# Transformer layer: attention, two layer norms, block-quantised linear, over four batches

A Trainium2 kernel in raw Bass, and a series of changes to it. Each change is traced through the code, then its result is given.

The kernel runs four batches of 1024 tokens through 16-head attention, an output projection, a residual and norm, a linear layer on block-quantised activations, and a second residual and norm. Queries and keys are split into bf16 parts on VectorE and GpSimd, saved to DRAM and reloaded as stacked rows in `q_stack` and `k_stack`. TensorE alternates units that feed the row maximum with units that feed the exponential, over a ring of three two-bank PSUM slots, with a spare unit for projections. VectorE takes maxima and runs most of the tail, ScalarE exponentiates and copies out of PSUM, GpSimd does subtractions and rounding, and the sync queue issues the DMAs. Each engine has its own instruction stream, and hand-counted semaphores such as `parts_v`, `parts_g`, `tail_v` and `tail_g` order every shared buffer.

## The inputs

The reference program's inputs, by name, type and shape:

~~~text
L0_attn_x: float32 [4, 1024, 128]
L0_attn_Wq: float32 [128, 128]
L0_attn_bq: float32 [128]
L0_attn_Wk: float32 [128, 128]
L0_attn_bk: float32 [128]
L0_attn_Wv: float32 [128, 128]
L0_attn_bv: float32 [128]
L0_attn_Wo: float32 [128, 128]
L0_attn_bo: float32 [128]
L0_ffn_weight: float32 [128, 128]
L0_ffn_bias: float32 [128]
L0_ffn_delta_w: float32 [128, 4]
L0_ffn_delta_act: float32 [1]
~~~

## The kernel

This version passes the check below. Parts that the changes do not touch are left out, as marked.

~~~python
import math
from contextlib import ExitStack
import concourse.bass as bass
from concourse import mybir
F32 = mybir.dt.float32
BF16 = mybir.dt.bfloat16
I32 = mybir.dt.int32
ALU = mybir.AluOpType
ACT = mybir.ActivationFunctionType
AX = mybir.AxisListType
B, L, D = 4, 1024, 128
HEADS, HD = 16, 8
SLOTS = 4
HPS = HEADS // SLOTS
HALF = L // 2
KT = L // 128
HALVES = 2 * SLOTS
TOTAL_HALVES = B * HALVES
PAIRS = 16
TERMS = [(0, 0), (0, 1), (0, 2), (1, 0), (1, 1), (2, 0)]
PROD_ROWS = HD * len(TERMS)
BIAS_ROWS = 3
SHIFT_ROWS = 2
MAX_K = PROD_ROWS + BIAS_ROWS
EXP_K = MAX_K + SHIFT_ROWS
ODD = 64
VW = 32
BLK = 32
NBLK = D // BLK
FP4_MAX = 6.0
TINY = 1e-30
EPS = 1e-5
EXPONENT = 0x7F800000
ROUND = 1.5 * 2.0 ** 23 * 0.5
QSCALE = 1.0 / math.sqrt(HD)
V_TAIL = ["sums_inverted", "attended", "residual1", "stats1", "moments1", "normed1", "amax", "amax_kept", "power", "scale",
          "inverse", "factor", "clipped", "exponents", "rounder", "residual2", "stats2", "moments2", "normed2"]
G_TAIL = ["x_biased", "var1", "rstd1", "z", "normed1_biased", "rounded_up", "rounded", "quantised", "var2", "rstd2"]
def v_tail(tb, step):
    return tb * len(V_TAIL) + V_TAIL.index(step) + 1
def g_tail(tb, step):
    return tb * len(G_TAIL) + G_TAIL.index(step) + 1
def max_slot(k):
    return (2 * k + (k >= 8)) % 3
def exp_slot(k):
    return (2 * k + 1 + (k >= 8)) % 3
OTHER_SLOT = 16 % 3
def layer(nc, x, Wq, bq, Wk, bk, Wv, bv, Wo, bo, Wf, bf_, dw, da, key_rows, one_rows, ident_f, ident_b, out):
    q_rows = nc.dram_tensor("query_rows", (B, PROD_ROWS, HEADS, L), BF16, kind="Internal").ap()
    k_rows = nc.dram_tensor("key_rows_scratch", (B, PROD_ROWS, HEADS, L), BF16, kind="Internal").ap()
    shift_dram = nc.dram_tensor("shift_scratch", (TOTAL_HALVES, 32, 128), BF16, kind="Internal").ap()
    heads_dram = nc.dram_tensor("head_outputs", (B, SLOTS, 128, L), F32, kind="Internal").ap()
    ctx = ExitStack()
    with ctx:
        def sb(name, shape, dt=F32):
            return ctx.enter_context(nc.sbuf_tensor(name, shape, dt))
        def sem(name):
            return ctx.enter_context(nc.semaphore(name))
# ... lines 59 to 107 left out
        psum = ctx.enter_context(nc.psum_tensor("psum", [128, 8, 512], F32))
        head_sum = psum[:, 6:8, :]
        def ring(s):
            return psum[:, 2 * s:2 * s + 2, :]
        w_loaded = sem("w_loaded")
        consts_loaded = sem("consts_loaded")
        x_loaded = sem("x_loaded")
        stack_loaded = [sem(f"stack_loaded{i}") for i in range(SLOTS)]
        stack_consts = sem("stack_consts")
        q_saved, k_saved = sem("q_saved"), sem("k_saved")
        shift_saved = sem("shift_saved")
        shift_loaded = [sem(f"shift_loaded{i}") for i in range(2)]
        heads_saved = [sem(f"heads_saved{i}") for i in range(2)]
        heads_loaded = sem("heads_loaded")
        x_res_loaded = sem("x_res_loaded")
        res_free = sem("res_free")
        max_ready, max_taken = sem("max_ready"), sem("max_taken")
        scores_ready, probs_ready = sem("scores_ready"), sem("probs_ready")
        pv_done, heads_copied = sem("pv_done"), sem("heads_copied")
        shift_hi, shift_lo, shift_trn = sem("shift_hi"), sem("shift_lo"), sem("shift_trn")
        v_staged = sem("v_staged")
        xT_ready, xT_copied = sem("xT_ready"), sem("xT_copied")
        q_ready, q_copied, k_ready, k_copied = sem("q_ready"), sem("q_copied"), sem("k_ready"), sem("k_copied")
        v_ready, v_copied = sem("v_ready"), sem("v_copied")
        parts_v, parts_g = sem("parts_v"), sem("parts_g")
# ... lines 133 to 136 left out
        W_LOADS, CONST_LOADS = 16 * 5, 16 * 9
        def has_max(h):
            return h + 2 < TOTAL_HALVES
        block = ctx.enter_context(nc.Block())
        @block.sync
        def _(sp):
            def load_x(nb):
                if not (isinstance(nb, int) and nb == 0):
                    sp.wait_ge(xT_ready, nb)
                sp.dma_start(x_in[:, :, :], x[nb, :, :].rearrange("(t p) d -> p t d", p=128)).then_inc(x_loaded, 16)
            def save_parts(nb, rows, parts, done, count):
                sp.wait_ge(parts_g, nb * 4 + count)
                for t, term in enumerate(TERMS):
                    part = term[0] if rows is q_rows else term[1]
                    sp.dma_start(rows[nb, HD * t:HD * (t + 1), :, :].rearrange("d h t -> h d t"),
                                 parts[:, part, :]).then_inc(done, 16)
            def load_stack(nb, slot):
                if not (isinstance(nb, int) and nb == 0):
                    sp.wait_ge(scores_ready, (nb - 1) * HALVES * PAIRS + (2 * slot + 2) * PAIRS)
                sp.wait_ge(q_saved, (nb + 1) * 16 * len(TERMS))
                sp.wait_ge(k_saved, (nb + 1) * 16 * len(TERMS))
                hs = slice(HPS * slot, HPS * (slot + 1))
                for n, row in enumerate((0, ODD)):
                    sp.dma_start(q_stack[row:row + PROD_ROWS, slot, :, :], q_rows[nb, :, hs, :])\
                      .then_inc(stack_loaded[slot], 16)
                    sp.dma_start(k_stack[row:row + PROD_ROWS, slot, :, :],
                                 k_rows[nb, :, hs, n * HALF:(n + 1) * HALF]).then_inc(stack_loaded[slot], 16)
            def place_shift(b, h):
                H = b * HALVES + h
                slot, qh = h // 2, h % 2
                sp.wait_ge(shift_trn, H + 1)
                sp.dma_start(shift_dram[H, :, :].rearrange("c (g r) -> g c r", g=4), shift_turned[:, :])\
                  .then_inc(shift_saved, 16)
                sp.wait_ge(shift_saved, 16 * (H + 1))
                src = shift_dram[H, :, :].rearrange("(s h t) q -> s h (t q)", s=2, h=HPS)
                for row in (MAX_K, ODD + MAX_K):
                    sp.dma_start(q_stack[row:row + SHIFT_ROWS, slot, :, qh * HALF:(qh + 1) * HALF], src)\
                      .then_inc(shift_loaded[h % 2], 16)
            def save_heads(b, h):
                sp.wait_ge(heads_copied, b * HALVES + h + 1)
                sp.dma_start(heads_dram[b, h // 2, :, (h % 2) * HALF:(h % 2 + 1) * HALF], heads_sb[:, h % 2, :])\
                  .then_inc(heads_saved[h % 2], 16)
            def load_residual(tb):
                if not (isinstance(tb, int) and tb == 0):
                    sp.wait_ge(max_taken, (tb + 1) * HALVES * PAIRS)
                sp.dma_start(x_res[:, :, :], x[tb, :, :].rearrange("(t p) d -> p t d", p=128))\
                  .then_inc(x_res_loaded, 16)
            def load_heads(tb):
                for p in range(2):
                    sp.wait_ge(heads_saved[p], 16 * SLOTS * (tb + 1))
                if not (isinstance(tb, int) and tb == 0):
                    sp.wait_ge(scores_ready, (tb + 1) * HALVES * PAIRS)
                rows = heads_dram[tb, :, :, :].rearrange("s (h r) t -> (s h) r t", r=VW)
                sp.dma_start(denom[:, :], rows[:, HD:2 * HD, :]).then_inc(heads_loaded, 16)
                sp.dma_start(numer[:, :], rows[:, 0:HD, :]).then_inc(heads_loaded, 16)
            def store_out(tb):
                sp.wait_ge(tail_v, v_tail(tb, "normed2"))
                sp.dma_start(out[tb, :, :].rearrange("(t p) d -> p t d", p=128), res[:, :, :])\
                  .then_inc(res_free, 16)
            load_x(0)
            sp.dma_start(idf[:, :], ident_f).then_inc(w_loaded, 16)
            for n, w in enumerate((Wq, Wk, Wv, Wo)):
                sp.dma_start(w_in[:, n, :], w).then_inc(w_loaded, 16)
            sp.dma_start(bias_cols[:, 0:1], bq.rearrange("(p o) -> p o", o=1)).then_inc(consts_loaded, 16)
            sp.dma_start(bias_cols[:, 1:2], bk.rearrange("(p o) -> p o", o=1)).then_inc(consts_loaded, 16)
            sp.dma_start(wf, Wf).then_inc(consts_loaded, 16)
            sp.dma_start(deltas[:, 0:NBLK], dw).then_inc(consts_loaded, 16)
            sp.dma_start(deltas[:, NBLK:NBLK + 1], da.partition_broadcast(128)).then_inc(consts_loaded, 16)
# ... lines 205 to 207 left out
            for n, row in enumerate((0, ODD)):
                sp.dma_start(q_stack[row + PROD_ROWS:row + MAX_K, :, :, :], one_rows).then_inc(stack_consts, 16)
                sp.dma_start(k_stack[row + PROD_ROWS:row + EXP_K, :, :, :],
                             key_rows[:, :, :, n * HALF:(n + 1) * HALF].rearrange("r s h t -> r (s h) t"))\
                  .then_inc(stack_consts, 16)
            save_parts(0, q_rows, q_parts, q_saved, 2)
            save_parts(0, k_rows, k_parts, k_saved, 4)
# ... lines 215 to 244 left out
                        store_out(tb)
            batch_row(0, True, False)
            with sp.Fori(1, B - 1) as b:
                batch_row(b, False, False)
            batch_row(B - 1, False, True)
            save_heads(B - 1, HALVES - 1)
            load_residual(B - 1)
            load_heads(B - 1)
            store_out(B - 1)
            sp.wait_ge(res_free, 16 * (B + 1))
        @block.tensor
        def _(pe):
            def scores_unit(dst, stat, mov, rows):
                for n, row in enumerate((0, ODD)):
                    mm = nc.tensor.matmul(dst[:, n, :], stat(row, row + rows), mov(row, row + rows),
                                          start=True, stop=True)
                return mm
            def max_unit(h, k, s):
                slot, head, qt = h // 2, k // 4, k % 4
                q0 = (h % 2) * HALF + qt * 128
                scores_unit(ring(s), lambda a, z: q_stack[a:z, slot, head, q0:q0 + 128],
                            lambda a, z: k_stack[a:z, slot, head, :], MAX_K).then_inc(max_ready, 1)
            def exp_unit(h, k, s):
                slot, qh, tp, head = h // 2, h % 2, k // 4, k % 4
                scores_unit(ring(s), lambda a, z: k_stack[a:z, slot, head, tp * 128:(tp + 1) * 128],
                            lambda a, z: q_stack[a:z, slot, head, qh * HALF:(qh + 1) * HALF], EXP_K)\
                    .then_inc(scores_ready, 1)
            def weigh_values(b, h, kt):
                H = b * HALVES + h
                slot = h // 2
                pe.wait_ge(probs_ready, H * PAIRS + 4 * (kt // 2) + 4)
                if kt == 0:
                    if h % 2 == 0:
                        pe.wait_ge(v_staged, b * SLOTS + slot + 1)
                    if not (isinstance(H, int) and H < 2):
                        pe.wait_ge(heads_copied, H - 1)
# ... lines 281 to 286 left out
            def turn_x(nb, s):
                pe.wait_ge(x_loaded, 16 * (nb + 1))
                for t in range(KT):
                    mm = nc.tensor.transpose(ring(s)[:, t // 4, (t % 4) * 128:(t % 4 + 1) * 128],
                                             x_in[:, t, :], idf[:, :])
                mm.then_inc(xT_ready, 1)
            def project(nb, s, w, ready):
                pe.wait_ge(xT_copied, nb + 1)
                for n in range(2):
                    mm = nc.tensor.matmul(ring(s)[:, n, :], wT[:, w, :], xT[:, n * 512:(n + 1) * 512],
                                          start=True, stop=True)
                mm.then_inc(ready, 1)
            def project_values(nb, s):
                pe.wait_ge(xT_copied, nb + 1)
                for t in range(KT):
                    mm = nc.tensor.matmul(ring(s)[:, t // 4, (t % 4) * 128:(t % 4 + 1) * 128],
                                          xT[:, t * 128:(t + 1) * 128], wT[:, 2, :], start=True, stop=True)
                mm.then_inc(v_ready, 1)
            def project_out(tb, s):
                pe.wait_ge(tail_v, v_tail(tb, "attended"))
                for t in range(KT):
                    mm = nc.tensor.matmul(ring(s)[:, t // 4, (t % 4) * 128:(t % 4 + 1) * 128],
                                          numer[:, t * 128:(t + 1) * 128], wT[:, 3, :], start=True, stop=True)
                mm.then_inc(o_ready, 1)
            def turn_quantised(tb, s):
                pe.wait_ge(tail_g, g_tail(tb, "quantised"))
                dst = ring(s)[:, 0, :].bitcast(BF16)
                for t in range(KT):
                    mm = nc.tensor.transpose(dst[:, t * 128:(t + 1) * 128], xq[:, t, :], idb[:, :])
                mm.then_inc(xqT_ready, 1)
            def linear(tb, s):
                pe.wait_ge(xqT_copied, tb + 1)
                for t in range(KT):
                    for n in range(3):
                        mm = nc.tensor.matmul(ring(s)[:, t // 4, (t % 4) * 128:(t % 4 + 1) * 128],
                                              xqT[:, t * 128:(t + 1) * 128], wf_parts[:, n, :],
                                              start=(n == 0), stop=(n == 2))
                mm.then_inc(f_ready, 1)
            pe.wait_ge(w_loaded, W_LOADS)
            turn_x(0, 0)
            for n in range(4):
                mm = nc.tensor.transpose(psum[:, 6, n * 128:(n + 1) * 128], w_in[:, n, :], idf[:, :])
            mm.then_inc(prep_w, 1)
            pe.wait_ge(prep_v, 1)
            project(0, 1, 0, q_ready)
            project(0, 2, 1, k_ready)
            project_values(0, 0)
            pe.wait_ge(prep_wf, 1)
            nc.tensor.transpose(psum[:, 7, 0:128], wf_z, idf[:, :]).then_inc(prep_w, 1)
            pe.wait_ge(stack_consts, 16 * 4)
            pe.wait_ge(stack_loaded[0], 16 * 4)
            for m in range(2 * PAIRS):
                if m == 0:
                    pe.wait_ge(v_copied, 1)
                elif m == 1:
                    pe.wait_ge(q_copied, 1)
                elif m == 2:
                    pe.wait_ge(k_copied, 1)
                else:
                    pe.wait_ge(max_taken, m - 2)
                max_unit(m // PAIRS, m % PAIRS, m % 3)
            def batch_row(b, first, last):
                nb, tb = b + 1, b - 1
                for h in range(HALVES):
                    H = b * HALVES + h
                    with_max = not last or h + 2 < HALVES
                    mb, mh = (b, h + 2) if h + 2 < HALVES else (nb, h + 2 - HALVES)
                    other = [not last, not last, not last, not first, not last, False, not first, not first][h]
                    for k in range(PAIRS):
                        g = H * PAIRS + k
                        if with_max:
                            if k == 0 and mh % 2 == 0:
                                pe.wait_ge(stack_loaded[mh // 2], (mb + 1) * 16 * 4)
                            if first and h == 0 and k < 2:
                                pe.wait_ge(max_taken, 2 * PAIRS - 1)
                            elif k == 8:
                                pe.wait_ge(max_taken, g + 2 * PAIRS)
                            else:
                                pe.wait_ge(probs_ready, g - 1)
                            if k == 9 and other:
                                wait_other(b, h)
                            max_unit(mh, k, max_slot(k))
                        if k == 0:
                            pe.wait_ge(shift_loaded[h % 2], 32 * ((b * HALVES + h) // 2 + 1)
                                       if isinstance(b, int) else 32 * (b * SLOTS + h // 2 + 1))
                        if k == 8:
                            pe.wait_ge(probs_ready, g)
                        elif with_max:
                            pe.wait_ge(max_taken, g + 2 * PAIRS)
                        else:
                            if k == 0:
                                pe.wait_ge(max_taken, TOTAL_HALVES * PAIRS)
                            pe.wait_ge(probs_ready, g - 2)
                            if k == 10 and other:
# ... lines 381 to 406 left out
            def wait_other(b, h):
                nb, tb = b + 1, b - 1
                if h == 0:
                    pe.wait_ge(xT_copied, nb + 1)
                if h == 1:
                    pe.wait_ge(q_copied, nb + 1)
                if h == 2:
                    pe.wait_ge(k_copied, nb + 1)
                if h == 3:
                    pe.wait_ge(tail_v, v_tail(tb, "residual1"))
                if h == 4:
                    pe.wait_ge(v_copied, nb + 1)
                if h == 6:
                    pe.wait_ge(xqT_copied, tb + 1)
                if h == 7:
                    pe.wait_ge(tail_v, v_tail(tb, "residual2"))
# ... lines 423 to 426 left out
            for kt in (KT - 2, KT - 1):
                weigh_values(B - 1, HALVES - 1, kt)
            pe.wait_ge(probs_ready, TOTAL_HALVES * PAIRS)
            project_out(B - 1, 0)
            turn_quantised(B - 1, 1)
            linear(B - 1, 2)
        @block.scalar
        def _(act):
            def flat(t):
                return t.rearrange("p a b -> p (a b)")
            def copy_xT(nb, s):
                act.wait_ge(xT_ready, nb + 1)
                if not (isinstance(nb, int) and nb == 0):
                    act.wait_ge(v_ready, nb)
                nc.scalar.activation(xT[:, :], flat(ring(s)), ACT.Identity).then_inc(xT_copied, 1)
            def copy_q(nb, s):
                act.wait_ge(q_ready, nb + 1)
                if not (isinstance(nb, int) and nb == 0):
                    act.wait_ge(parts_g, 4 * nb)
                nc.scalar.activation(q_full[:, :], flat(ring(s)), ACT.Identity,
                                     bias=bias_cols[:, 2:3], scale=QSCALE).then_inc(q_copied, 1)
            def copy_k(nb, s):
                act.wait_ge(k_ready, nb + 1)
                if not (isinstance(nb, int) and nb == 0):
                    act.wait_ge(parts_g, 4 * nb)
                nc.scalar.activation(k_full[:, :].rearrange("p (e t r) -> p e t r", e=2, r=128),
                                     flat(ring(s)).rearrange("p (t e r) -> p e t r", e=2, r=128),
                                     ACT.Identity, bias=bias_cols[:, 1:2]).then_inc(k_copied, 1)
            def copy_v(nb, s):
                act.wait_ge(v_ready, nb + 1)
                if not (isinstance(nb, int) and nb == 0):
                    act.wait_ge(v_staged, nb * SLOTS)
                nc.scalar.activation(flat(v_full[:, :, :]), flat(ring(s)), ACT.Identity).then_inc(v_copied, 1)
            def copy_xqT(tb, s):
                act.wait_ge(xqT_ready, tb + 1)
                nc.scalar.activation(xqT[:, :], ring(s)[:, 0, :].bitcast(BF16), ACT.Identity).then_inc(xqT_copied, 1)
            def copy_heads(b, h):
                H = b * HALVES + h
                act.wait_ge(pv_done, (H + 1) * KT)
                if not (isinstance(H, int) and H < 2):
                    act.wait_ge(heads_saved[h % 2], 16 * (b * SLOTS + h // 2))
                nc.scalar.activation(heads_sb[:, h % 2, :], head_sum[:, h % 2, :], ACT.Identity)\
                    .then_inc(heads_copied, 1)
            act.wait_ge(consts_loaded, CONST_LOADS)
            nc.scalar.activation(tanhs[:, :], deltas[:, :], ACT.Tanh, scale=4.0).then_inc(prep_act, 1)
            act.wait_ge(prep_act, 1)
            nc.scalar.activation(tweak[:, :], tanhs[:, :], ACT.Exp, scale=0.5 * math.log(2.0)).then_inc(prep_act, 1)
            nc.scalar.activation(bias_cols[:, 2:3], bias_cols[:, 0:1], ACT.Identity, scale=QSCALE)\
                .then_inc(prep_act, 1)
            copy_xT(0, 0)
            act.wait_ge(prep_act, 3)
            copy_q(0, 1)
            copy_k(0, 2)
            copy_v(0, 0)
            def batch_row(b, first, last):
                nb, tb = b + 1, b - 1
                for h in range(HALVES):
                    H = b * HALVES + h
                    for k in range(PAIRS):
                        act.wait_ge(scores_ready, H * PAIRS + k + 1)
                        if not (first and h == 0):
                            act.wait_ge(pv_done, (H - 1) * KT + 2 * (k // 4) + 2)
                        nc.scalar.activation(flat(probs[:, k, :, :]), flat(ring(exp_slot(k))), ACT.Exp)\
                            .then_inc(probs_ready, 1)
# ... lines 491 to 512 left out
        def _(dve):
            def flat(t):
                return t.rearrange("p a b -> p (a b)")
            def blocks(t):
                return t[:, :, :].rearrange("p t (n e) -> p (t n) e", e=BLK)
            def take_max(mb, mh, k, s):
                Hm = mb * HALVES + mh
                dve.wait_ge(max_ready, Hm * PAIRS + k + 1)
                if k == 0 and not (isinstance(Hm, int) and Hm < 2):
                    dve.wait_ge(shift_lo, Hm - 1)
                nc.vector.tensor_reduce(neg_max[:, mh % 2, k:k + 1], flat(ring(s)), op=ALU.max, axis=AX.X,
                                        negate=True).then_inc(max_taken, 1)
            def shift_high(b, h):
                H = b * HALVES + h
                dve.wait_ge(max_taken, (H + 1) * PAIRS)
                if not (isinstance(H, int) and H == 0):
                    dve.wait_ge(shift_trn, H)
                nc.vector.tensor_copy(shift_parts[:, 0:16], neg_max[:, h % 2, :]).then_inc(shift_hi, 1)
            def shift_turn(b, h):
                H = b * HALVES + h
                dve.wait_ge(shift_lo, H + 1)
                if not (isinstance(H, int) and H == 0):
                    dve.wait_ge(shift_saved, 16 * H)
                nc.vector.transpose(shift_turned[:, :], shift_parts[:, :]).then_inc(shift_trn, 1)
            def q_hi(nb):
                dve.wait_ge(q_copied, nb + 1)
                if not (isinstance(nb, int) and nb == 0):
                    dve.wait_ge(q_saved, nb * 16 * len(TERMS))
                nc.vector.tensor_copy(q_parts[:, 0, :], q_full[:, :]).then_inc(parts_v, 1)
            def q_mid(nb):
                dve.wait_ge(parts_g, 4 * nb + 1)
                nc.vector.tensor_copy(q_parts[:, 1, :], rest[:, :]).then_inc(parts_v, 1)
            def k_hi(nb):
                dve.wait_ge(k_copied, nb + 1)
                if not (isinstance(nb, int) and nb == 0):
                    dve.wait_ge(k_saved, nb * 16 * len(TERMS))
                nc.vector.tensor_copy(k_parts[:, 0, :], k_full[:, :]).then_inc(parts_v, 1)
            def k_mid(nb):
                dve.wait_ge(parts_g, 4 * nb + 3)
                nc.vector.tensor_copy(k_parts[:, 1, :], rest[:, :]).then_inc(parts_v, 1)
            def invert_sums(tb):
                dve.wait_ge(heads_loaded, 32 * (tb + 1))
                nc.vector.reciprocal(denom[:, :], denom[:, :]).then_inc(tail_v, 1)
            def attended(tb):
                dve.wait_ge(tail_v, v_tail(tb, "sums_inverted"))
                nc.vector.tensor_tensor(numer[:, :], numer[:, :], denom[:, :], ALU.mult).then_inc(tail_v, 1)
            def residual1(tb, s):
                dve.wait_ge(o_ready, tb + 1)
                dve.wait_ge(tail_g, g_tail(tb, "x_biased"))
                dve.wait_ge(res_free, 16 * (tb + 1))
                nc.vector.tensor_tensor(flat(res[:, :, :]), flat(ring(s)), flat(x_res[:, :, :]), ALU.add)\
                    .then_inc(tail_v, 1)
            def row_stats(tb, after, done):
                dve.wait_ge(tail_v, v_tail(tb, after))
                for t in range(KT):
                    last = nc.vector.bn_stats(stats[:, t, :], res[:, t, :])
                last.then_inc(tail_v, 1)
            def wait_stats(tb, which):
                dve.wait_ge(tail_v, v_tail(tb, which))
            def row_moments():
                for t in range(KT):
                    last = nc.vector.bn_aggr(moments[:, t, :], stats[:, t, :])
                last.then_inc(tail_v, 1)
            def normalise(tb, g_step, dst):
                dve.wait_ge(tail_g, g_tail(tb, g_step))
                for t in range(KT):
                    last = nc.vector.tensor_scalar(dst[:, t, :], res[:, t, :], moments[:, t, 0:1], rstd[:, t:t + 1],
                                                   ALU.subtract, ALU.mult)
                last.then_inc(tail_v, 1)
            def block_amax(tb):
                dve.wait_ge(tail_v, v_tail(tb, "normed1"))
                nc.vector.tensor_reduce(amax[:, :], blocks(normed), op=ALU.max, axis=AX.X,
                                        apply_absolute_value=True).then_inc(tail_v, 1)
            def amax_kept(tb):
                dve.wait_ge(tail_v, v_tail(tb, "amax"))
                nc.vector.tensor_scalar(amax[:, :], amax[:, :], TINY, None, ALU.max).then_inc(tail_v, 1)
            def block_power(tb):
                dve.wait_ge(tail_v, v_tail(tb, "amax_kept"))
                nc.vector.tensor_scalar(power[:, :].bitcast(I32), amax[:, :].bitcast(I32), EXPONENT, None,
                                        ALU.bitwise_and).then_inc(tail_v, 1)
            def block_scale(tb):
                dve.wait_ge(tail_v, v_tail(tb, "power"))
                nc.vector.tensor_scalar(scale[:, :], power[:, :], 0.25, None, ALU.mult).then_inc(tail_v, 1)
            def block_inverse(tb):
                dve.wait_ge(tail_v, v_tail(tb, "scale"))
                nc.vector.reciprocal(inv[:, :], scale[:, :]).then_inc(tail_v, 1)
            def block_factor(tb):
                dve.wait_ge(tail_v, v_tail(tb, "inverse"))
                nc.vector.tensor_scalar(inv[:, :], inv[:, :], inv_tweak[:, 0:1], None, ALU.mult).then_inc(tail_v, 1)
            def clip(tb):
                dve.wait_ge(tail_g, g_tail(tb, "z"))
                nc.vector.tensor_scalar(flat(z[:, :, :]), flat(z[:, :, :]), FP4_MAX, -FP4_MAX, ALU.min, ALU.max)\
                    .then_inc(tail_v, 1)
            def exponents(tb):
                dve.wait_ge(tail_v, v_tail(tb, "clipped"))
                nc.vector.tensor_scalar(flat(rounder[:, :, :]).bitcast(I32), flat(z[:, :, :]).bitcast(I32),
                                        EXPONENT, None, ALU.bitwise_and).then_inc(tail_v, 1)
            def make_rounder(tb):
                dve.wait_ge(tail_v, v_tail(tb, "exponents"))
                nc.vector.tensor_scalar(flat(rounder[:, :, :]), flat(rounder[:, :, :]), 1.0, ROUND, ALU.max, ALU.mult)\
                    .then_inc(tail_v, 1)
            def residual2(tb, s):
                dve.wait_ge(f_ready, tb + 1)
                dve.wait_ge(tail_g, g_tail(tb, "normed1_biased"))
                nc.vector.scalar_tensor_tensor(out=flat(res[:, :, :]), in0=flat(ring(s)),
                                               scalar=tweak[:, NBLK:NBLK + 1], in1=flat(normed_b[:, :, :]),
                                               op0=ALU.mult, op1=ALU.add).then_inc(tail_v, 1)
            done = [0]
            def chain(ins):
                done[0] += 1
                ins.then_inc(prep_v, 1)
                dve.wait_ge(prep_v, done[0])
            dve.wait_ge(prep_w, 1)
            chain(nc.vector.tensor_copy(flat(wT[:, :, :]), psum[:, 6, :]))
            nc.vector.memset(eps_t[:, :], EPS).then_inc(res_free, 16)
            nc.vector.memset(minus_half[:, :], -0.5)
            nc.vector.memset(v_stage[:, :, :, :, :].rearrange("p s t h c -> p (s t h) c")[:, :, HD:VW], 1.0)\
                .then_inc(ones_set, 1)
            q_hi(0)
            q_mid(0)
            k_hi(0)
            k_mid(0)
            dve.wait_ge(prep_act, 2)
            wblk = wf.rearrange("p (n e) -> p n e", e=BLK)
# ... lines 637 to 666 left out
            def batch_row(b, first, last):
                nb, tb = b + 1, b - 1
                for h in range(HALVES):
# ... lines 670 to 672 left out
                    for k in range(PAIRS):
# ... lines 674 to 682 left out
                            if k == 4:
                                shift_turn(sb_, sh)
                        if not last:
                            if (h, k) == (2, 2):
                                q_hi(nb)
                            if (h, k) == (2, 8):
                                q_mid(nb)
                            if (h, k) == (3, 2):
                                k_hi(nb)
                            if (h, k) == (3, 9):
                                k_mid(nb)
                        if not first:
                            if (h, k) == (2, 11):
                                invert_sums(tb)
                            if (h, k) == (2, 13):
                                attended(tb)
                            if (h, k) == (3, 8):
                                residual1(tb, OTHER_SLOT)
                            if (h, k) == (3, 11):
                                row_stats(tb, "residual1", "stats1")
                            if (h, k) == (3, 12):
                                row_moments()
                            if (h, k) == (3, 15):
                                normalise(tb, "rstd1", normed)
                            if (h, k) == (4, 0):
                                block_amax(tb)
# ... lines 709 to 715 left out
                                block_inverse(tb)
                            if (h, k) == (4, 6):
                                block_factor(tb)
                            if (h, k) == (4, 12):
                                clip(tb)
                            if (h, k) == (4, 13):
                                exponents(tb)
                            if (h, k) == (4, 14):
                                make_rounder(tb)
                            if (h, k) == (7, 8):
                                residual2(tb, OTHER_SLOT)
                            if (h, k) == (7, 11):
                                row_stats(tb, "residual2", "stats2")
                            if (h, k) == (7, 12):
                                row_moments()
                            if (h, k) == (7, 15):
                                normalise(tb, "rstd2", res)
            batch_row(0, True, False)
            with dve.Fori(1, B - 1) as b:
# ... lines 735 to 759 left out
        def _(pool):
            def flat(t):
                return t.rearrange("p a b -> p (a b)")
            def blocks(t):
                return t[:, :, :].rearrange("p t (n e) -> p (t n) e", e=BLK)
            each = [128, KT * NBLK, BLK]
            def shift_low(b, h):
                H = b * HALVES + h
                pool.wait_ge(shift_hi, H + 1)
                nc.gpsimd.tensor_tensor(shift_parts[:, 16:32], neg_max[:, h % 2, :], shift_parts[:, 0:16],
                                        ALU.subtract).then_inc(shift_lo, 1)
            def q_rest(nb):
                pool.wait_ge(parts_v, 4 * nb + 1)
                if not (isinstance(nb, int) and nb == 0):
                    pool.wait_ge(parts_g, 4 * nb)
                nc.gpsimd.tensor_tensor(rest[:, :], q_full[:, :], q_parts[:, 0, :], ALU.subtract).then_inc(parts_g, 1)
            def q_lo(nb):
                pool.wait_ge(parts_v, 4 * nb + 2)
                nc.gpsimd.tensor_tensor(q_parts[:, 2, :], rest[:, :], q_parts[:, 1, :], ALU.subtract)\
                    .then_inc(parts_g, 1)
            def k_rest(nb):
                pool.wait_ge(parts_v, 4 * nb + 3)
                pool.wait_ge(parts_g, 4 * nb + 2)
                nc.gpsimd.tensor_tensor(rest[:, :], k_full[:, :], k_parts[:, 0, :], ALU.subtract).then_inc(parts_g, 1)
            def k_lo(nb):
                pool.wait_ge(parts_v, 4 * nb + 4)
                nc.gpsimd.tensor_tensor(k_parts[:, 2, :], rest[:, :], k_parts[:, 1, :], ALU.subtract)\
                    .then_inc(parts_g, 1)
            def stage_values(nb, slot):
                pool.wait_ge(v_copied, nb + 1)
                if not (isinstance(nb, int) and nb == 0):
                    pool.wait_ge(pv_done, (nb - 1) * HALVES * KT + (2 * slot + 2) * KT)
                cols = slice(slot * HPS * HD, (slot + 1) * HPS * HD)
                for t in range(KT):
                    last = nc.gpsimd.tensor_tensor(
                        v_stage[:, slot, t, :, 0:HD], v_full[:, t, cols].rearrange("p (h d) -> p h d", d=HD),
                        bias_all[:, 0, cols].rearrange("p (h d) -> p h d", d=HD), ALU.add)
                last.then_inc(v_staged, 1)
            def x_biased(tb):
                pool.wait_ge(x_res_loaded, 16 * (tb + 1))
                nc.gpsimd.tensor_tensor(x_res[:, :, :], x_res[:, :, :],
                                        bias_all[:, 1:2, :].broadcast_to([128, KT, D]), ALU.add).then_inc(tail_g, 1)
            def root(tb, v_step, g_step):
                pool.wait_ge(tail_v, v_tail(tb, v_step))
                nc.gpsimd.tensor_tensor(var_eps[:, :], moments[:, :, 1], eps_t[:, :], ALU.add).then_inc(tail_g, 1)
                pool.wait_ge(tail_g, g_tail(tb, g_step))
                nc.gpsimd.tensor_tensor(rstd[:, :], var_eps[:, :], minus_half[:, :], ALU.pow).then_inc(tail_g, 1)
            def make_z(tb):
                pool.wait_ge(tail_v, v_tail(tb, "factor"))
                nc.gpsimd.tensor_tensor(blocks(z), blocks(normed), inv[:, :].unsqueeze(2).broadcast_to(each),
                                        ALU.mult).then_inc(tail_g, 1)
            def normed1_biased(tb):
                nc.gpsimd.tensor_tensor(normed_b[:, :, :], normed[:, :, :],
                                        bias_all[:, 2:3, :].broadcast_to([128, KT, D]), ALU.add).then_inc(tail_g, 1)
            def round_up(tb):
                pool.wait_ge(tail_v, v_tail(tb, "rounder"))
                nc.gpsimd.tensor_tensor(flat(z[:, :, :]), flat(z[:, :, :]), flat(rounder[:, :, :]), ALU.add)\
                    .then_inc(tail_g, 1)
            def round_back(tb):
                pool.wait_ge(tail_g, g_tail(tb, "rounded_up"))
                nc.gpsimd.tensor_tensor(flat(z[:, :, :]), flat(z[:, :, :]), flat(rounder[:, :, :]), ALU.subtract)\
                    .then_inc(tail_g, 1)
            def quantised(tb):
                pool.wait_ge(tail_g, g_tail(tb, "rounded"))
                nc.gpsimd.tensor_tensor(blocks(xq), blocks(z), scale[:, :].unsqueeze(2).broadcast_to(each),
                                        ALU.mult).then_inc(tail_g, 1)
            q_rest(0)
            q_lo(0)
# ... lines 828 to 879 left out
def kernel(L0_attn_x, L0_attn_Wq, L0_attn_bq, L0_attn_Wk, L0_attn_bk, L0_attn_Wv, L0_attn_bv, L0_attn_Wo,
# ... lines 881 to 905 left out
    ins = [nc.dram_tensor(n, a.shape, mybir.dt.from_np(a.dtype), kind="ExternalInput").ap() for n, a in arrays.items()]
    out = nc.dram_tensor("out", (B, L, D), F32, kind="ExternalOutput").ap()
# ... lines 908 to 911 left out
~~~

## The check

Each version is built for the chip and then run in the instruction-level simulator with its race detector on. The run must end, and the outputs must be finite and agree with the reference within bounds. A version can fail by a data race (a PSUM bank conflict among them), a semaphore race, a deadlock, NaN or inf, wrong values, a read of memory that it has not written, or a refusal by the build. The simulator fills memory that was never written with NaN and refuses most reads of bytes that still belong to an earlier tile.

## Change 1, to the kernel above

~~~diff
--- before.py
+++ after.py
@@ -120,7 +120,7 @@
         heads_saved = [sem(f"heads_saved{i}") for i in range(2)]
         heads_loaded = sem("heads_loaded")
         x_res_loaded = sem("x_res_loaded")
-        res_free = sem("res_free")
+        out_stored = sem("out_stored")
         max_ready, max_taken = sem("max_ready"), sem("max_taken")
         scores_ready, probs_ready = sem("scores_ready"), sem("probs_ready")
         pv_done, heads_copied = sem("pv_done"), sem("heads_copied")
@@ -178,21 +178,26 @@
                   .then_inc(heads_saved[h % 2], 16)
             def load_residual(tb):
                 if not (isinstance(tb, int) and tb == 0):
-                    sp.wait_ge(max_taken, (tb + 1) * HALVES * PAIRS)
+                    sp.wait_ge(tail_v, tb * len(V_TAIL))
                 sp.dma_start(x_res[:, :, :], x[tb, :, :].rearrange("(t p) d -> p t d", p=128))\
                   .then_inc(x_res_loaded, 16)
             def load_heads(tb):
+                saved, used = 16 * SLOTS * (tb + 1), tb * len(G_TAIL)
+                first_row = tb * SLOTS * 128
+                if not isinstance(tb, int):
+                    saved, used, first_row = sp.snap(saved), sp.snap(used), sp.snap(first_row)
                 for p in range(2):
-                    sp.wait_ge(heads_saved[p], 16 * SLOTS * (tb + 1))
+                    sp.wait_ge(heads_saved[p], saved)
                 if not (isinstance(tb, int) and tb == 0):
-                    sp.wait_ge(scores_ready, (tb + 1) * HALVES * PAIRS)
-                rows = heads_dram[tb, :, :, :].rearrange("s (h r) t -> (s h) r t", r=VW)
+                    sp.wait_ge(o_ready, tb)
+                    sp.wait_ge(tail_g, used)
+                rows = heads_dram.rearrange("b s p t -> (b s p) t")[bass.ds(first_row, SLOTS * 128), :]
+                rows = rows.rearrange("(h r) t -> h r t", r=VW)
+                sp.dma_start(numer[:, :], rows[:, 0:HD, :]).then_inc(heads_loaded, 16)
                 sp.dma_start(denom[:, :], rows[:, HD:2 * HD, :]).then_inc(heads_loaded, 16)
-                sp.dma_start(numer[:, :], rows[:, 0:HD, :]).then_inc(heads_loaded, 16)
             def store_out(tb):
                 sp.wait_ge(tail_v, v_tail(tb, "normed2"))
-                sp.dma_start(out[tb, :, :].rearrange("(t p) d -> p t d", p=128), res[:, :, :])\
-                  .then_inc(res_free, 16)
+                sp.dma_start(out[tb, :, :].rearrange("(t p) d -> p t d", p=128), res[:, :, :]).then_inc(out_stored, 16)
             load_x(0)
             sp.dma_start(idf[:, :], ident_f).then_inc(w_loaded, 16)
             for n, w in enumerate((Wq, Wk, Wv, Wo)):
@@ -251,7 +256,7 @@
             load_residual(B - 1)
             load_heads(B - 1)
             store_out(B - 1)
-            sp.wait_ge(res_free, 16 * (B + 1))
+            sp.wait_ge(out_stored, 16 * B)
         @block.tensor
         def _(pe):
             def scores_unit(dst, stat, mov, rows):
@@ -459,6 +464,8 @@
                 nc.scalar.activation(flat(v_full[:, :, :]), flat(ring(s)), ACT.Identity).then_inc(v_copied, 1)
             def copy_xqT(tb, s):
                 act.wait_ge(xqT_ready, tb + 1)
+                if not (isinstance(tb, int) and tb == 0):
+                    act.wait_ge(f_ready, tb)
                 nc.scalar.activation(xqT[:, :], ring(s)[:, 0, :].bitcast(BF16), ACT.Identity).then_inc(xqT_copied, 1)
             def copy_heads(b, h):
                 H = b * HALVES + h
@@ -559,7 +566,8 @@
             def residual1(tb, s):
                 dve.wait_ge(o_ready, tb + 1)
                 dve.wait_ge(tail_g, g_tail(tb, "x_biased"))
-                dve.wait_ge(res_free, 16 * (tb + 1))
+                if not (isinstance(tb, int) and tb == 0):
+                    dve.wait_ge(out_stored, 16 * tb)
                 nc.vector.tensor_tensor(flat(res[:, :, :]), flat(ring(s)), flat(x_res[:, :, :]), ALU.add)\
                     .then_inc(tail_v, 1)
             def row_stats(tb, after, done):
@@ -624,7 +632,7 @@
                 dve.wait_ge(prep_v, done[0])
             dve.wait_ge(prep_w, 1)
             chain(nc.vector.tensor_copy(flat(wT[:, :, :]), psum[:, 6, :]))
-            nc.vector.memset(eps_t[:, :], EPS).then_inc(res_free, 16)
+            nc.vector.memset(eps_t[:, :], EPS)
             nc.vector.memset(minus_half[:, :], -0.5)
             nc.vector.memset(v_stage[:, :, :, :, :].rearrange("p s t h c -> p (s t h) c")[:, :, HD:VW], 1.0)\
                 .then_inc(ones_set, 1)
@@ -689,14 +697,14 @@
                                 q_mid(nb)
                             if (h, k) == (3, 2):
                                 k_hi(nb)
-                            if (h, k) == (3, 9):
+                            if (h, k) == (3, 8):
                                 k_mid(nb)
                         if not first:
                             if (h, k) == (2, 11):
                                 invert_sums(tb)
                             if (h, k) == (2, 13):
                                 attended(tb)
-                            if (h, k) == (3, 8):
+                            if (h, k) == (3, 10):
                                 residual1(tb, OTHER_SLOT)
                             if (h, k) == (3, 11):
                                 row_stats(tb, "residual1", "stats1")
@@ -722,7 +730,7 @@
                                 exponents(tb)
                             if (h, k) == (4, 14):
                                 make_rounder(tb)
-                            if (h, k) == (7, 8):
+                            if (h, k) == (7, 10):
                                 residual2(tb, OTHER_SLOT)
                             if (h, k) == (7, 11):
                                 row_stats(tb, "residual2", "stats2")
@@ -770,8 +778,6 @@
                                         ALU.subtract).then_inc(shift_lo, 1)
             def q_rest(nb):
                 pool.wait_ge(parts_v, 4 * nb + 1)
-                if not (isinstance(nb, int) and nb == 0):
-                    pool.wait_ge(parts_g, 4 * nb)
                 nc.gpsimd.tensor_tensor(rest[:, :], q_full[:, :], q_parts[:, 0, :], ALU.subtract).then_inc(parts_g, 1)
             def q_lo(nb):
                 pool.wait_ge(parts_v, 4 * nb + 2)
@@ -779,7 +785,6 @@
                     .then_inc(parts_g, 1)
             def k_rest(nb):
                 pool.wait_ge(parts_v, 4 * nb + 3)
-                pool.wait_ge(parts_g, 4 * nb + 2)
                 nc.gpsimd.tensor_tensor(rest[:, :], k_full[:, :], k_parts[:, 0, :], ALU.subtract).then_inc(parts_g, 1)
             def k_lo(nb):
                 pool.wait_ge(parts_v, 4 * nb + 4)
~~~

The change replaces `res_free` with `out_stored`, puts other waits in `load_residual` and `load_heads`, drops the `parts_g` waits in `q_rest` and `k_rest`, and moves `k_mid` and both residual steps. Two things are to be checked: whether `residual1` and `residual2` can run before any step that depends on the PE passing `wait_other`, and whether `q_lo` finishes reading `rest` before `k_rest` overwrites it.

Where `with_max` is set, `wait_other(b, 3)` and `wait_other(b, 7)` stand at `k == 9`, before `max_unit(mh, k, max_slot(k))`, and hold unit 9 until `residual1` or `residual2` has raised `tail_v`. Unit 9 uses slot 19 % 3 = 1, which is also `OTHER_SLOT`. The diff moves both residuals from step 8 to step 10, so any `take_max` of unit 9 issued ahead of step 10 closes a circle. Such a circle concerns only rows with `not first`, and the prologue comes before them.

In the prologue `q_hi(0)`, `q_mid(0)` and `k_hi(0)` bring `parts_v` to 3. `q_mid` waits for `parts_g` 1, given by `q_rest`; `k_hi` waits only for `k_copied`, and `copy_k(0)` only for `k_ready`. `q_lo` reads `rest` and brings `parts_g` to 2, a count that none of them needs.

`k_rest` now waits for `parts_v` 3 alone, so its write of `rest` is unordered with that read. By the Trainium skill's GPSIMD Engine Reference each core finishes its own 16 partitions before the next instruction, so a chip is likely unharmed by this pair; the race detector's rule is broken.

Verdict: it fails with a data race.

Result: the version failed with a data race.

~~~text
RaceCondition: Single-core race (core 0)
WRITE(rest) without proper synchronization with prior op READ(rest) which is Pool instruction #7, but this WRITE is only synchronized with Pool instructions through #6.
Prior Instruction I-8103 :  PL TensorTensor wait:S[parts_v]>=2 out=[dt.bfloat16@q_parts_set+2048:[[3072, 128], [1, 1024]]] in=[dt.float32@rest_set:[[1024, 128], [1, 1024]], dt.bfloat16@q_parts_set+1024:[[3072, 128], [1, 1024]]] op=AluOpType.subtract  update:S[parts_g]++1
Current Instruction I-8105 :  PL TensorTensor wait:S[parts_v]>=3 out=[dt.float32@rest_set:[[1024, 128], [1, 1024]]] in=[dt.float32@k_full_set:[[1024, 128], [1, 1024]], dt.bfloat16@k_parts_set:[[3072, 128], [1, 1024]]] op=AluOpType.subtract  update:S[parts_g]++1
~~~

## Change 2, to the kernel above

~~~diff
--- before.py
+++ after.py
@@ -120,7 +120,7 @@
         heads_saved = [sem(f"heads_saved{i}") for i in range(2)]
         heads_loaded = sem("heads_loaded")
         x_res_loaded = sem("x_res_loaded")
-        res_free = sem("res_free")
+        out_stored = sem("out_stored")
         max_ready, max_taken = sem("max_ready"), sem("max_taken")
         scores_ready, probs_ready = sem("scores_ready"), sem("probs_ready")
         pv_done, heads_copied = sem("pv_done"), sem("heads_copied")
@@ -178,21 +178,20 @@
                   .then_inc(heads_saved[h % 2], 16)
             def load_residual(tb):
                 if not (isinstance(tb, int) and tb == 0):
-                    sp.wait_ge(max_taken, (tb + 1) * HALVES * PAIRS)
+                    sp.wait_ge(tail_v, tb * len(V_TAIL))
                 sp.dma_start(x_res[:, :, :], x[tb, :, :].rearrange("(t p) d -> p t d", p=128))\
                   .then_inc(x_res_loaded, 16)
             def load_heads(tb):
                 for p in range(2):
                     sp.wait_ge(heads_saved[p], 16 * SLOTS * (tb + 1))
                 if not (isinstance(tb, int) and tb == 0):
-                    sp.wait_ge(scores_ready, (tb + 1) * HALVES * PAIRS)
+                    sp.wait_ge(f_ready, tb)
                 rows = heads_dram[tb, :, :, :].rearrange("s (h r) t -> (s h) r t", r=VW)
                 sp.dma_start(denom[:, :], rows[:, HD:2 * HD, :]).then_inc(heads_loaded, 16)
                 sp.dma_start(numer[:, :], rows[:, 0:HD, :]).then_inc(heads_loaded, 16)
             def store_out(tb):
                 sp.wait_ge(tail_v, v_tail(tb, "normed2"))
-                sp.dma_start(out[tb, :, :].rearrange("(t p) d -> p t d", p=128), res[:, :, :])\
-                  .then_inc(res_free, 16)
+                sp.dma_start(out[tb, :, :].rearrange("(t p) d -> p t d", p=128), res[:, :, :]).then_inc(out_stored, 16)
             load_x(0)
             sp.dma_start(idf[:, :], ident_f).then_inc(w_loaded, 16)
             for n, w in enumerate((Wq, Wk, Wv, Wo)):
@@ -251,7 +250,7 @@
             load_residual(B - 1)
             load_heads(B - 1)
             store_out(B - 1)
-            sp.wait_ge(res_free, 16 * (B + 1))
+            sp.wait_ge(out_stored, 16 * B)
         @block.tensor
         def _(pe):
             def scores_unit(dst, stat, mov, rows):
@@ -459,6 +458,8 @@
                 nc.scalar.activation(flat(v_full[:, :, :]), flat(ring(s)), ACT.Identity).then_inc(v_copied, 1)
             def copy_xqT(tb, s):
                 act.wait_ge(xqT_ready, tb + 1)
+                if not (isinstance(tb, int) and tb == 0):
+                    act.wait_ge(f_ready, tb)
                 nc.scalar.activation(xqT[:, :], ring(s)[:, 0, :].bitcast(BF16), ACT.Identity).then_inc(xqT_copied, 1)
             def copy_heads(b, h):
                 H = b * HALVES + h
@@ -559,7 +560,8 @@
             def residual1(tb, s):
                 dve.wait_ge(o_ready, tb + 1)
                 dve.wait_ge(tail_g, g_tail(tb, "x_biased"))
-                dve.wait_ge(res_free, 16 * (tb + 1))
+                if not (isinstance(tb, int) and tb == 0):
+                    dve.wait_ge(out_stored, 16 * tb)
                 nc.vector.tensor_tensor(flat(res[:, :, :]), flat(ring(s)), flat(x_res[:, :, :]), ALU.add)\
                     .then_inc(tail_v, 1)
             def row_stats(tb, after, done):
@@ -624,7 +626,7 @@
                 dve.wait_ge(prep_v, done[0])
             dve.wait_ge(prep_w, 1)
             chain(nc.vector.tensor_copy(flat(wT[:, :, :]), psum[:, 6, :]))
-            nc.vector.memset(eps_t[:, :], EPS).then_inc(res_free, 16)
+            nc.vector.memset(eps_t[:, :], EPS)
             nc.vector.memset(minus_half[:, :], -0.5)
             nc.vector.memset(v_stage[:, :, :, :, :].rearrange("p s t h c -> p (s t h) c")[:, :, HD:VW], 1.0)\
                 .then_inc(ones_set, 1)
@@ -689,14 +691,14 @@
                                 q_mid(nb)
                             if (h, k) == (3, 2):
                                 k_hi(nb)
-                            if (h, k) == (3, 9):
+                            if (h, k) == (3, 8):
                                 k_mid(nb)
                         if not first:
                             if (h, k) == (2, 11):
                                 invert_sums(tb)
                             if (h, k) == (2, 13):
                                 attended(tb)
-                            if (h, k) == (3, 8):
+                            if (h, k) == (3, 10):
                                 residual1(tb, OTHER_SLOT)
                             if (h, k) == (3, 11):
                                 row_stats(tb, "residual1", "stats1")
@@ -722,7 +724,7 @@
                                 exponents(tb)
                             if (h, k) == (4, 14):
                                 make_rounder(tb)
-                            if (h, k) == (7, 8):
+                            if (h, k) == (7, 10):
                                 residual2(tb, OTHER_SLOT)
                             if (h, k) == (7, 11):
                                 row_stats(tb, "residual2", "stats2")
@@ -770,8 +772,6 @@
                                         ALU.subtract).then_inc(shift_lo, 1)
             def q_rest(nb):
                 pool.wait_ge(parts_v, 4 * nb + 1)
-                if not (isinstance(nb, int) and nb == 0):
-                    pool.wait_ge(parts_g, 4 * nb)
                 nc.gpsimd.tensor_tensor(rest[:, :], q_full[:, :], q_parts[:, 0, :], ALU.subtract).then_inc(parts_g, 1)
             def q_lo(nb):
                 pool.wait_ge(parts_v, 4 * nb + 2)
@@ -779,7 +779,6 @@
                     .then_inc(parts_g, 1)
             def k_rest(nb):
                 pool.wait_ge(parts_v, 4 * nb + 3)
-                pool.wait_ge(parts_g, 4 * nb + 2)
                 nc.gpsimd.tensor_tensor(rest[:, :], k_full[:, :], k_parts[:, 0, :], ALU.subtract).then_inc(parts_g, 1)
             def k_lo(nb):
                 pool.wait_ge(parts_v, 4 * nb + 4)
~~~

The change replaces `res_free` with `out_stored`, gates `load_heads` on `f_ready`, removes the `parts_g` waits from `q_rest` and `k_rest`, and reschedules `k_mid`, `residual1` and `residual2`. Two things are to be checked: whether `k_rest` writes `rest` only after `q_lo` has read it, and whether no `take_max` ahead of a residual step needs a `max_unit` that `wait_other` holds behind that step.

`q_lo` reads `rest` and gives the second of a batch's four `parts_g` increments; `k_rest` then overwrites `rest`. The only wait left in `k_rest` is `pool.wait_ge(parts_v, 4 * nb + 3)`. For batch 0 the three increments come from `q_hi(0)`, which waits for `q_copied`, `q_mid(0)`, which waits for `parts_g` 1 from `q_rest`, and `k_hi(0)`, which waits for `k_copied`.

No link of that chain needs `parts_g` 2. The write is therefore ordered after `q_rest` but not after the read in `q_lo`, which is a data race on `rest` in the prologue. Both instructions cover the same 128 partitions, and the Trainium skill's GPSIMD Engine Reference has each core finish its share before starting the next instruction, so for this pair likely only the detector's rule is broken.

Where `with_max` is set, at `k == 9` of h = 3 and h = 7, `wait_other` holds unit 9 until the residual, which now stands at step 10. Any `take_max` of unit 9 ahead of that step would wait in a circle. Such a circle needs a row with `not first`, so the prologue's race is met first.

Verdict: it fails with a data race.

Result: the version failed with a data race.

~~~text
RaceCondition: Single-core race (core 0)
WRITE(rest) without proper synchronization with prior op READ(rest) which is Pool instruction #7, but this WRITE is only synchronized with Pool instructions through #6.
Prior Instruction I-8092 :  PL TensorTensor wait:S[parts_v]>=2 out=[dt.bfloat16@q_parts_set+2048:[[3072, 128], [1, 1024]]] in=[dt.float32@rest_set:[[1024, 128], [1, 1024]], dt.bfloat16@q_parts_set+1024:[[3072, 128], [1, 1024]]] op=AluOpType.subtract  update:S[parts_g]++1
Current Instruction I-8094 :  PL TensorTensor wait:S[parts_v]>=3 out=[dt.float32@rest_set:[[1024, 128], [1, 1024]]] in=[dt.float32@k_full_set:[[1024, 128], [1, 1024]], dt.bfloat16@k_parts_set:[[3072, 128], [1, 1024]]] op=AluOpType.subtract  update:S[parts_g]++1
~~~

## Change 3, to the kernel above

~~~diff
--- before.py
+++ after.py
@@ -120,7 +120,7 @@
         heads_saved = [sem(f"heads_saved{i}") for i in range(2)]
         heads_loaded = sem("heads_loaded")
         x_res_loaded = sem("x_res_loaded")
-        res_free = sem("res_free")
+        out_stored = sem("out_stored")
         max_ready, max_taken = sem("max_ready"), sem("max_taken")
         scores_ready, probs_ready = sem("scores_ready"), sem("probs_ready")
         pv_done, heads_copied = sem("pv_done"), sem("heads_copied")
@@ -178,21 +178,20 @@
                   .then_inc(heads_saved[h % 2], 16)
             def load_residual(tb):
                 if not (isinstance(tb, int) and tb == 0):
-                    sp.wait_ge(max_taken, (tb + 1) * HALVES * PAIRS)
+                    sp.wait_ge(tail_v, tb * len(V_TAIL))
                 sp.dma_start(x_res[:, :, :], x[tb, :, :].rearrange("(t p) d -> p t d", p=128))\
                   .then_inc(x_res_loaded, 16)
             def load_heads(tb):
                 for p in range(2):
                     sp.wait_ge(heads_saved[p], 16 * SLOTS * (tb + 1))
                 if not (isinstance(tb, int) and tb == 0):
-                    sp.wait_ge(scores_ready, (tb + 1) * HALVES * PAIRS)
+                    sp.wait_ge(f_ready, tb)
                 rows = heads_dram[tb, :, :, :].rearrange("s (h r) t -> (s h) r t", r=VW)
                 sp.dma_start(denom[:, :], rows[:, HD:2 * HD, :]).then_inc(heads_loaded, 16)
                 sp.dma_start(numer[:, :], rows[:, 0:HD, :]).then_inc(heads_loaded, 16)
             def store_out(tb):
                 sp.wait_ge(tail_v, v_tail(tb, "normed2"))
-                sp.dma_start(out[tb, :, :].rearrange("(t p) d -> p t d", p=128), res[:, :, :])\
-                  .then_inc(res_free, 16)
+                sp.dma_start(out[tb, :, :].rearrange("(t p) d -> p t d", p=128), res[:, :, :]).then_inc(out_stored, 16)
             load_x(0)
             sp.dma_start(idf[:, :], ident_f).then_inc(w_loaded, 16)
             for n, w in enumerate((Wq, Wk, Wv, Wo)):
@@ -251,7 +250,7 @@
             load_residual(B - 1)
             load_heads(B - 1)
             store_out(B - 1)
-            sp.wait_ge(res_free, 16 * (B + 1))
+            sp.wait_ge(out_stored, 16 * B)
         @block.tensor
         def _(pe):
             def scores_unit(dst, stat, mov, rows):
@@ -459,6 +458,8 @@
                 nc.scalar.activation(flat(v_full[:, :, :]), flat(ring(s)), ACT.Identity).then_inc(v_copied, 1)
             def copy_xqT(tb, s):
                 act.wait_ge(xqT_ready, tb + 1)
+                if not (isinstance(tb, int) and tb == 0):
+                    act.wait_ge(f_ready, tb)
                 nc.scalar.activation(xqT[:, :], ring(s)[:, 0, :].bitcast(BF16), ACT.Identity).then_inc(xqT_copied, 1)
             def copy_heads(b, h):
                 H = b * HALVES + h
@@ -559,7 +560,8 @@
             def residual1(tb, s):
                 dve.wait_ge(o_ready, tb + 1)
                 dve.wait_ge(tail_g, g_tail(tb, "x_biased"))
-                dve.wait_ge(res_free, 16 * (tb + 1))
+                if not (isinstance(tb, int) and tb == 0):
+                    dve.wait_ge(out_stored, 16 * tb)
                 nc.vector.tensor_tensor(flat(res[:, :, :]), flat(ring(s)), flat(x_res[:, :, :]), ALU.add)\
                     .then_inc(tail_v, 1)
             def row_stats(tb, after, done):
@@ -624,7 +626,7 @@
                 dve.wait_ge(prep_v, done[0])
             dve.wait_ge(prep_w, 1)
             chain(nc.vector.tensor_copy(flat(wT[:, :, :]), psum[:, 6, :]))
-            nc.vector.memset(eps_t[:, :], EPS).then_inc(res_free, 16)
+            nc.vector.memset(eps_t[:, :], EPS)
             nc.vector.memset(minus_half[:, :], -0.5)
             nc.vector.memset(v_stage[:, :, :, :, :].rearrange("p s t h c -> p (s t h) c")[:, :, HD:VW], 1.0)\
                 .then_inc(ones_set, 1)
@@ -770,8 +772,6 @@
                                         ALU.subtract).then_inc(shift_lo, 1)
             def q_rest(nb):
                 pool.wait_ge(parts_v, 4 * nb + 1)
-                if not (isinstance(nb, int) and nb == 0):
-                    pool.wait_ge(parts_g, 4 * nb)
                 nc.gpsimd.tensor_tensor(rest[:, :], q_full[:, :], q_parts[:, 0, :], ALU.subtract).then_inc(parts_g, 1)
             def q_lo(nb):
                 pool.wait_ge(parts_v, 4 * nb + 2)
~~~

The change replaces `res_free` with `out_stored`, gates `load_residual` on `tail_v` and `load_heads` on `f_ready`, adds an `f_ready` wait to `copy_xqT`, and removes the `parts_g` wait from `q_rest`. Two things are to be checked: whether `k_lo` finishes reading `rest` before the next batch's `q_rest` overwrites it, and whether `f_ready` covers every earlier use of `numer` and `denom`.

`k_lo(nb - 1)` is the last reader of `rest` in its batch and raises `parts_g` to 4 * nb. `copy_q(nb)` keeps `act.wait_ge(parts_g, 4 * nb)` and then raises `q_copied`; `q_hi` waits for that and raises `parts_v` to 4 * nb + 1, the count `q_rest` needs. The read of `rest` is thus over before `q_rest` writes, without the dropped wait. Inside a batch `k_rest` still waits for `q_lo`.

`denom` is used by `invert_sums` and `attended`, and later in the tail, as `rounder`, by `exponents`, `make_rounder`, `round_up` and `round_back`; `numer` is used by `attended` and `project_out`. `residual1(tb - 1)` waits for `o_ready` tb, so it follows `invert_sums`, `attended` and `project_out`. From it the tail runs through "factor", `make_z`, `exponents`, `make_rounder`, `round_up`, `round_back`, `quantised`, `turn_quantised` and `copy_xqT` to `linear`, which raises `f_ready` to tb. `load_heads(tb)` waits for exactly that.

`store_out(tb - 1)` brings `out_stored` to 16 * tb, the count in `residual1(tb)`, and four stores give the final 16 * B. `tail_v` at tb * 19 includes `residual1(tb - 1)`, the last reader of `x_res`, before `load_residual` overwrites it.

Verdict: it passes the check.

Result: the version passed the check.
